# A change to a kernel

A Trainium2 kernel in raw Bass. Each change is traced through the code before it is run; then its result is given, and at the end why.

## The inputs

From the reference program:

~~~python
kernel_name = 'mk_seq_preln_d4_jaxref_r8_bd7ac8'
~~~

The reference program's inputs, by name, type and shape:

~~~text
L0_attn_hidden_states: float32 [8, 512, 128]
L0_attn_q_proj_w: float32 [128, 128]
L0_attn_k_proj_w: float32 [128, 128]
L0_attn_v_proj_w: float32 [128, 128]
L0_attn_b_proj_w: float32 [4, 128]
L0_attn_q_conv_w: float32 [128, 4]
L0_attn_k_conv_w: float32 [128, 4]
L0_attn_v_conv_w: float32 [128, 4]
L0_attn_fir_short_w: float32 [4, 32, 5]
L0_attn_fir_long_w: float32 [4, 32, 64]
L0_attn_fuse_w1: float32 [128, 144]
L0_attn_fuse_b1: float32 [128]
L0_attn_fuse_w2: float32 [4, 128]
L0_attn_fuse_b2: float32 [4]
L0_attn_logit_temp: float32 [1]
L0_attn_res_scale_short: float32 [1]
L0_attn_res_scale_long: float32 [1]
L0_attn_o_norm_w: float32 [32]
L0_attn_o_proj_w: float32 [128, 128]
L0_ffn_Wr: float32 [128, 8]
L0_ffn_br: float32 [8]
L0_ffn_W1: float32 [8, 128, 512]
L0_ffn_W2: float32 [8, 512, 128]
L1_attn_Wq: float32 [4, 128, 128]
L1_attn_Wk: float32 [4, 128, 128]
L1_attn_Wv: float32 [4, 128, 128]
L1_attn_Wo: float32 [4, 128, 128]
L1_attn_bo: float32 [4, 128]
L1_attn_ln1_g: float32 [4, 128]
L1_attn_ln1_b: float32 [4, 128]
L1_attn_W1: float32 [4, 128, 512]
L1_attn_b1: float32 [4, 512]
L1_attn_W2: float32 [4, 512, 128]
L1_attn_b2: float32 [4, 128]
L1_attn_ln2_g: float32 [4, 128]
L1_attn_ln2_b: float32 [4, 128]
L1_ffn_gate_w: float32 [8, 128]
L1_ffn_ln_gamma: float32 [128]
L1_ffn_ln_beta: float32 [128]
L1_ffn_fc1s: float32 [8, 512, 128]
L1_ffn_b1s: float32 [8, 512]
L1_ffn_fc2s: float32 [8, 128, 512]
L1_ffn_b2s: float32 [8, 128]
L2_attn_ln1_g: float32 [128]
L2_attn_ln1_b: float32 [128]
L2_attn_ln2_g: float32 [128]
L2_attn_ln2_b: float32 [128]
L2_attn_rms_in_w: float32 [128]
L2_attn_Wq: float32 [128, 128]
L2_attn_Wk: float32 [128, 128]
L2_attn_Wv: float32 [128, 256]
L2_attn_conv_q_w: float32 [128, 4]
L2_attn_conv_k_w: float32 [128, 4]
L2_attn_conv_v_w: float32 [256, 4]
L2_attn_Wa: float32 [128, 4]
L2_attn_dt_bias: float32 [4]
L2_attn_A_log: float32 [4]
L2_attn_Wb: float32 [128, 4]
L2_attn_Wg: float32 [128, 256]
L2_attn_o_norm_w: float32 [64]
L2_attn_Wo: float32 [256, 128]
L2_attn_W2: float32 [128, 128]
L2_attn_b2: float32 [128]
L2_ffn_wqkv: float32 [2, 128, 1536]
L2_ffn_q_scale: float32 [2, 64]
L2_ffn_k_scale: float32 [2, 64]
L2_ffn_wo: float32 [2, 512, 128]
L2_ffn_ln_g: float32 [2, 128]
L2_ffn_ln_b: float32 [2, 128]
L2_ffn_w1: float32 [2, 128, 682]
L2_ffn_b1: float32 [2, 682]
L2_ffn_w2: float32 [2, 341, 128]
L2_ffn_b2: float32 [2, 128]
L3_attn_W_write: float32 [128, 128]
L3_attn_W_read: float32 [128, 128]
L3_attn_decay: float32 []
L3_attn_log_alpha: float32 []
L3_ffn_Wgate: float32 [128, 8]
L3_ffn_bgate: float32 [8]
L3_ffn_W1: float32 [8, 128, 256]
L3_ffn_b1: float32 [8, 256]
L3_ffn_W2: float32 [8, 128, 256]
L3_ffn_b2: float32 [8, 256]
L3_ffn_Wg: float32 [8, 256, 256]
L3_ffn_bg: float32 [8, 256]
L3_ffn_Wl: float32 [8, 256, 256]
L3_ffn_bl: float32 [8, 256]
L3_ffn_W3: float32 [8, 256, 128]
L3_ffn_b3: float32 [8, 128]
~~~

## The kernel

This version passes the check below. Parts that the changes do not touch are left out, as marked.

~~~python
from contextlib import ExitStack
import numpy as np
import concourse.bass as bass
from concourse import mybir
F32, BF16 = mybir.dt.float32, mybir.dt.bfloat16
ALU = mybir.AluOpType
ACT = mybir.ActivationFunctionType
AX = mybir.AxisListType.X
P = 128
BATCH, SEQ, DIM = 8, 512, 128
TILES = SEQ // P
BANK = 512
LANES = 2
LANE_BANKS = 4
# ... lines 15 to 19 left out
class View:
    def __init__(self, steps, unit, strict):
        self.steps, self.unit, self.strict = steps, unit, strict
    def step(self, name=None):
        s = self.steps
        s.count += 1
        if name is not None:
            s.marks[self.unit, name] = s.count
        return s.sem, 1
    def mark(self, name):
        self.steps.marks[self.unit, name] = self.steps.count
    def at(self, name):
        if self.strict:
            return self.steps.sem, self.steps.marks[self.unit, name]
        return self.steps.sem, 1
    def last(self):
        return self.steps.sem, max(self.steps.count, 1)
class Note:
    def then_inc(self, sem, value):
        return self
# ... lines 40 to 45 left out
    def wait_ge(self, sem, value):
        if self.passed.get(sem.name, 0) < value:
            self.passed[sem.name] = value
            if self.real is not None:
                self.real.wait_ge(sem, value)
# ... lines 51 to 75 left out
        self.copy = real.copy if on else noted
# ... lines 77 to 91 left out
class Unit:
    def __init__(self, run, stage, b, before=None):
        self.b, self.lane, self.stage, self.before, self.after, self.previous = b, b % LANES, stage, before, None, None
# ... lines 95 to 97 left out
        self.rows, self.psum = slice(b * TILES, (b + 1) * TILES), run.psum[self.lane]
        self.pe, self.act, self.dve, self.pool = (View(run.steps[e, self.lane], (stage, b), run.strict)
                                                  for e in ("PE", "ACT", "DVE", "POOL"))
class Run:
    def __init__(self, nc, sems, marks, banks):
        on = nc is not None
        self.strict, self.banks, self.c = on, banks, None
# ... lines 105 to 122 left out
        for engine in (self.pe, self.act, self.dve, self.pool):
            self.meet(engine)
    def weights_landed(self, name):
        for engine in (self.pe, self.act, self.dve, self.pool):
# ... lines 127 to 165 left out
        tensor, at = piece[0], piece[1]
# ... lines 167 to 173 left out
    where, cols, at = {}, [], 0
# ... lines 175 to 183 left out
    def __init__(self, tensor, where, at=0):
        self.tensor, self.where, self.at = tensor, where, at
    def __call__(self, name, rows=None, cols=None):
        at, r, c = self.where[name]
# ... lines 188 to 239 left out
        self.tensor, self.where, at = tensor, {}, 0
# ... lines 241 to 277 left out
def turn(pe, u, c, bank, blocks, name, rows=P):
# ... lines 279 to 295 left out
    step = 1
# ... lines 297 to 339 left out
        for at in range(0, ROOM // P, BLANK_ROWS):
# ... lines 341 to 346 left out
        at = BATCH * TILES * picks
        self.chunk_row, self.chunk_expert = (run.indices[:, at + n * self.n:at + (n + 1) * self.n] for n in range(2))
        self.earlier, self.ones = (arena.take(P // 2).bitcast(BF16) for _ in range(2))
# ... lines 350 to 352 left out
        self.more, self.before = arena.take(EXPERTS, MOST_CHUNKS), arena.take(EXPERTS, EXPERTS)
# ... lines 354 to 466 left out
    rows, part, at = spread.rearrange("(t p) d -> p t d", p=P), Y.shape[1] // ROW_BUFFERS, []
# ... lines 468 to 472 left out
HEADS, DK = 4, 32
SMALL, QUARTERS = 32, 4
SMALL_LEVELS = 5
INVERTED = 2 * HEADS
# ... lines 477 to 481 left out
def every_head(mask):
    return mask.unsqueeze(1).broadcast_to([P, HEADS, P])
def every_chunk(mask):
    return mask.unsqueeze(1).broadcast_to([P, 2, P])
def pair_of(bank):
    return bank[:, :].rearrange("p (c a n) -> p c a n", c=2, a=2)
# ... lines 488 to 495 left out
def quarter(i):
    return slice(i * SMALL, (i + 1) * SMALL)
def half_of(g):
    return slice(2 * g * SMALL, 2 * (g + 1) * SMALL)
def delta_phases(pair):
    names = [f"score{pair}"]
# ... lines 502 to 507 left out
class Delta:
    def __init__(self, c, arena, dv, scaled):
        self.c, self.dv, self.width = c, dv, HEADS * dv
        self.NT, self.AT, self.X, self.XT, self.T1 = (arena.take(2, HEADS, P) for _ in range(5))
# ... lines 512 to 516 left out
        self.strict = arena.take(INVERTED, 2 * SMALL)
        self.strict_half = [self.strict[:, :, n * SMALL:(n + 1) * SMALL] for n in range(2)]
        self.part = blocks(whole(self.T1)[:, 0:small], SMALL)
        self.x_half, self.part_half = (blocks(whole(v)[:, 2 * small:], 2 * SMALL) for v in (self.X, self.T1))
        self.NT8, self.XT8 = (v.rearrange("p c h n -> p (c h) n") for v in (self.NT, self.XT))
        self.U = [arena.take(HEADS, dv) for _ in range(2)]
        self.S, self.gain = arena.take(HEADS * dv), arena.take(HEADS * dv)
        self.own = c(f"blocks{dv}")
        self.qS = arena.take(HEADS, dv) if scaled else None
    def score_pe(self, pe, u, pair, kT, kbq):
        for hh in range(HEADS):
# ... lines 528 to 532 left out
            made.then_inc(*u.pe.step(f"score{pair}_{hh}"))
        yield f"score{pair}"
    def start_dve(self, dve, u):
        dve.memset(self.XT, 0.0).then_inc(*u.dve.step())
        dve.memset(self.strict, 0.0).then_inc(*u.dve.step("strict_cleared"))
    def levels_pe(self, pe, u, pair, between):
        b = u.banks
        for n in range(1, SMALL_LEVELS):
            pe.wait_ge(*u.dve.at(f"x{pair}_{n - 1}"))
            if n == 1:
                pe.wait_ge(*u.act.at(f"strict{pair}"))
            for m in range(INVERTED):
                for g in map(half_of, range(2)):
                    made = pe.matmul(b[2][g, m * SMALL:(m + 1) * SMALL], self.strict[g, m, :], self.x[g, m, :])
# ... lines 547 to 551 left out
            for m in range(INVERTED):
                for q in map(quarter, range(QUARTERS)):
                    made = pe.matmul(packed(b[3][q, m * half:(m + 1) * half], n), self.part[q, m, :],
                                     odd_blocks(self.xt[q, m, :], n))
            made.then_inc(*u.pe.step(f"right{pair}_{n}"))
            next(between, None)
            yield f"right{pair}_{n}"
        pe.wait_ge(*u.dve.at(f"x{pair}_{SMALL_LEVELS - 1}"))
        for m in range(INVERTED):
            for i in (0, 2):
                made = pe.matmul(b[2][quarter(i + 1), m * SMALL:(m + 1) * SMALL], self.NT8[quarter(i), m, quarter(i + 1)],
                                 self.x[quarter(i), m, :])
        made.then_inc(*u.pe.step(f"left{pair}_5"))
        next(between, None)
        yield f"left{pair}_5"
        pe.wait_ge(*u.act.at(f"part{pair}_5"))
        pe.wait_ge(*u.dve.at(f"part{pair}_5"))
        for m in range(INVERTED):
            for i in (0, 2):
                made = pe.matmul(b[3][quarter(i), m * SMALL:(m + 1) * SMALL], self.part[quarter(i + 1), m, :],
                                 self.xt[quarter(i + 1), m, :])
        made.then_inc(*u.pe.step(f"right{pair}_5"))
        next(between, None)
        yield f"right{pair}_5"
        half = 2 * SMALL
        pe.wait_ge(*u.act.at(f"joined{pair}"))
        for m in range(INVERTED):
            made = pe.transpose(b[0][0:half, m * half:(m + 1) * half], self.XT8[0:half, m, 0:half],
                                self.c("ident", rows=(0, half), cols=(0, half)))
        made.then_inc(*u.pe.step(f"turned{pair}"))
        next(between, None)
        yield f"turn{pair}"
        pe.wait_ge(*u.act.at(f"x_half{pair}"))
        for m in range(INVERTED):
            made = pe.matmul(b[2][half:P, m * half:(m + 1) * half], self.NT8[0:half, m, half:P], self.x_half[0:half, m, :])
        made.then_inc(*u.pe.step(f"left{pair}_6"))
        next(between, None)
        yield f"left{pair}_6"
        pe.wait_ge(*u.act.at(f"part_half{pair}"))
        pe.wait_ge(*u.dve.at(f"joined{pair}"))
        for m in range(INVERTED):
            made = pe.matmul(b[3][0:half, m * half:(m + 1) * half], self.part_half[half:P, m, :], self.XT8[half:P, m, half:P])
# ... lines 594 to 602 stand in the diff
            yield f"left{pair}_{n}"
            yield f"right{pair}_{n}"
        act.wait_ge(*u.dve.at(f"xt{pair}_{SMALL_LEVELS - 1}"))
        for i in (0, 1):
            act.copy(self.XT8[quarter(i), :, quarter(i)], self.xt[quarter(i)]).then_inc(*u.act.step())
        act.wait_ge(*u.pe.at(f"left{pair}_5"))
        act.copy(self.part[quarter(1)], of_heads(b[2], INVERTED * SMALL, SMALL)[quarter(1)]).then_inc(*u.act.step(f"part{pair}_5"))
        for i in (2, 3):
            act.copy(self.XT8[quarter(i), :, quarter(i)], self.xt[quarter(i)]).then_inc(*u.act.step())
        yield f"left{pair}_5"
        act.wait_ge(*u.pe.at(f"right{pair}_5"))
        act.mul(self.XT8[quarter(0), :, quarter(1)], of_heads(b[3], INVERTED * SMALL, SMALL)[quarter(0)], -1.0).then_inc(
            *u.act.step(f"joined{pair}"))
        yield f"right{pair}_5"
        act.wait_ge(*u.pe.at(f"turned{pair}"))
        act.copy(self.x_half[0:half], of_heads(b[0], BANK, half)[0:half]).then_inc(*u.act.step(f"x_half{pair}"))
        yield f"turn{pair}"
        act.wait_ge(*u.pe.at(f"left{pair}_6"))
        act.copy(self.part_half[half:P], of_heads(b[2], BANK, half)[half:P]).then_inc(*u.act.step(f"part_half{pair}"))
        yield f"left{pair}_6"
        yield f"right{pair}_6"
    def level0_dve(self, dve, u, pair):
        dve.wait_ge(*u.act.at(f"strict{pair}"))
        dve.tensor_tensor(self.part, *self.strict_half, ALU.add).then_inc(*u.dve.step())
        dve.wait_ge(*u.dve.last())
        dve.tensor_tensor(self.part, self.part, per_tile(self.c("small0"), INVERTED), ALU.mult).then_inc(*u.dve.step())
        dve.wait_ge(*u.dve.last())
        dve.tensor_tensor(self.xt, per_tile(self.c("small_ident"), INVERTED), self.part, ALU.subtract).then_inc(*u.dve.step())
        dve.wait_ge(*u.dve.last())
        dve.transpose(self.x_columns, self.xt_columns).then_inc(*u.dve.step(f"x{pair}_0"))
    def levels_dve(self, dve, u, pair, between):
        b, half = u.banks, 2 * SMALL
        for n in range(1, SMALL_LEVELS):
            next(between, None)
            dve.wait_ge(*u.pe.at(f"left{pair}_{n}"))
            dve.tensor_tensor(self.part, of_heads(b[2], INVERTED * SMALL, SMALL), per_tile(self.c(f"small{n}"), INVERTED),
                              ALU.mult).then_inc(*u.dve.step(f"part{pair}_{n}"))
            yield f"left{pair}_{n}"
            next(between, None)
            dve.wait_ge(*u.pe.at(f"right{pair}_{n}"))
# ... lines 643 to 651 left out
        dve.tensor_copy(self.part[quarter(3)], of_heads(b[2], INVERTED * SMALL, SMALL)[quarter(3)]).then_inc(
# ... lines 653 to 656 left out
        dve.tensor_scalar(self.XT8[quarter(2), :, quarter(3)], of_heads(b[3], INVERTED * SMALL, SMALL)[quarter(2)], -1.0, None,
# ... lines 658 to 668 left out
    def wt_pe(self, pe, u, pair, kbe):
        for j in range(2):
            pe.wait_ge(*u.dve.at(f"whole{pair}"))
            for hh in range(HEADS):
# ... lines 673 to 680 left out
    def values_pe(self, pe, u, j, vb):
        bank, dv = u.banks[1], self.dv
        pe.matmul(bank[:, 0:self.width], self.WT[:, j, :], self.S, start=True, stop=False)
        for hh in range(HEADS):
            made = pe.matmul(bank[:, hh * dv:(hh + 1) * dv], self.XT[:, j, hh, :], vb[:, hh, :], start=False,
                             stop=hh == HEADS - 1)
# ... lines 687 to 694 left out
L0_ATTN_GROUPS = TILES * HEADS
def layout_l0_attn(w):
    bc = lambda v: np.broadcast_to(np.reshape(v, (1, -1)), (P, np.size(v)))
    stat_w = np.zeros((HEADS, 32, P), np.float32)
    stat_w[:, :L0_ATTN_STATS, :] = w["fuse_w1"][:, DIM:].T[None]
    return [("q", w["q_proj_w"].T), ("k", w["k_proj_w"].T), ("v", w["v_proj_w"].T), ("beta", w["b_proj_w"].T),
# ... lines 701 to 705 left out
            ("o_norm", np.tile(w["o_norm_w"], HEADS)[:, None]), ("o", w["o_proj_w"].T),
# ... lines 707 to 715 left out
class L0AttnLane:
    def __init__(self, c, arena, vT, shortT, vearly, vrow):
# ... lines 718 to 720 left out
        self.before = {name: arena.take(L0_ATTN_CONV - 1 + SEQ) for name in "qkv"}
        self.stat_rows = arena.take(TILES, HEADS, 32)
        self.z, self.zT = arena.take(TILES, P), arena.take(SEQ)
        self.qrow, self.krow, self.vb, self.kb, self.drow, self.kT = (arena.take(TILES, P) for _ in range(6))
        self.kbq, self.beta = arena.take(TILES, 2, P), arena.take(TILES, HEADS)
# ... lines 726 to 736 left out
class L0Attn:
# ... lines 738 to 770 left out
        act.activation(self.low, self.low, ACT.Exp).then_inc(*u.act.step("temp_exp"))
        act.wait_ge(*u.dve.at("temp_rest"))
        act.activation(self.temp_inv, self.one_more, ACT.Ln).then_inc(*u.act.step("temp_log"))
    def pe(self, pe, u):
        m, b, w, c = self.lanes[u.lane], u.banks, self.w, self.c
        d = m.delta
        yield "stats"
        pe.wait_ge(*u.dve.at("rows"))
        turn(pe, u, c, b[0], tiles_of(m.z), "z_turned")
        yield "features"
        pe.wait_ge(*u.act.at("zT"))
        for n, name in enumerate("vkq"):
            pe.matmul(b[1 + n][:, :], w(name), m.zT).then_inc(*u.pe.step(name))
        for t in range(TILES):
            made = pe.matmul(b[0][:, t * HEADS:(t + 1) * HEADS], m.zT[:, cols_of(t)], w("beta"))
        made.then_inc(*u.pe.step("beta"))
        yield "project"
        yield "convolve"
        for n, name in enumerate("vkq"):
            pe.wait_ge(*u.act.at(f"{name}_shaped"))
            turn(pe, u, c, b[1 + n], columns_of(m.shaped[name]), f"{name}_rows")
        turn(pe, u, c, b[0], [m.vT[:, t * P:(t + 1) * P] for t in range(TILES)], "v_early")
        yield "rows"
        pe.wait_ge(*u.act.at("v_early"))
        pe.wait_ge(*u.act.at("q_rows"))
        pe.matmul(b[3][:, :], w("fuse_hidden"), m.zT).then_inc(*u.pe.step("held"))
        pe.wait_ge(*u.dve.at("ready"))
        pe.wait_ge(*u.act.at("beta"))
        turn(pe, u, c, b[0], tiles_of(m.krow), "kT")
        turn(pe, u, c, b[1], tiles_of(m.kb), "kbT")
        turn(pe, u, c, b[2], tiles_of(m.qrow), "qT")
        yield "keys"
        if u.lane == 0:
            self.products = self.products_pe(pe, u)
        products = self.products
        for pair in range(CHUNKS // 2):
            if pair == 0:
                pe.wait_ge(*u.act.at("keyed"))
                pe.wait_ge(*u.act.at("held"))
            else:
# ... lines 811 to 816 stand in the diff
                chunk = 2 * pair + j
                pe.wait_ge(*u.act.at(f"wt_moved{pair}"))
                if chunk > 0:
                    pe.wait_ge(*u.dve.at(f"state{chunk - 1}"))
                    pe.wait_ge(*u.act.at(f"got{chunk - 1}"))
                else:
                    pe.wait_ge(*u.dve.at("cleared"))
                    pe.wait_ge(*self.first(u).dve.at("filtered"))
                d.values_pe(pe, u, j, chunk_heads(m.vb, chunk)).then_inc(*u.pe.step(f"u{chunk}"))
                pe.matmul(b[2][:, 0:P], m.kbq[:, chunk, 1, :], d.S, start=True, stop=False)
                yield f"u{chunk}"
                pe.wait_ge(*u.act.at(f"values{chunk}"))
                pe.matmul(b[3][:, 0:P], m.krow[:, chunk, :], all_heads(d.U[j])).then_inc(*u.pe.step(f"added{chunk}"))
                for hh in range(HEADS):
                    made = pe.matmul(b[2][:, hh * DK:(hh + 1) * DK], d.AT[:, j, hh, :], d.U[j][:, hh, :], start=False,
                                     stop=hh == HEADS - 1)
                made.then_inc(*u.pe.step(f"out{chunk}"))
                yield f"out{chunk}"
        pe.wait_ge(*u.dve.at(f"state{CHUNKS - 1}"))
        turn(pe, u, c, b[0], columns_of(m.shortT), "short_rows")
        yield "branches"
        yield "squares"
        pe.wait_ge(*u.act.at("lengths"))
        pe.wait_ge(*u.act.at(f"got{CHUNKS - 1}"))
        turn(pe, u, c, b[2], [m.stat_rows[:, t].rearrange("p h c -> p (h c)") for t in range(TILES)], "statT")
        yield "statistics"
        pe.wait_ge(*u.act.at("statT"))
        for hh in range(HEADS):
            part = (DK * hh, DK * hh + DK)
            pe.matmul(b[hh][:, :], w("fuse_stats", rows=part), m.shortT[part[0]:part[1], :]).then_inc(*u.pe.step(f"gate{hh}"))
        yield "gate"
        for hh in range(HEADS):
            pe.wait_ge(*u.act.at(f"hidden{hh}"))
            made = pe.matmul(b[0][DK * hh:DK * hh + DK, :], w("fuse_w2"), m.hidden[hh])
        made.then_inc(*u.pe.step("logit_rows"))
        yield "hidden"
        pe.wait_ge(*u.act.at("logit_rows"))
        turn(pe, u, c, b[1], columns_of(m.shortT), "logits")
        yield "logits"
        yield "softmax"
# ... lines 857 to 860 left out
        pe.wait_ge(*u.act.at("oT"))
        for t in range(TILES):
            made = pe.matmul(b[1][:, cols_of(t)], m.longT[:, cols_of(t)], w("o"))
        made.then_inc(*u.pe.step("projected"))
        yield "end"
    def act(self, act, u):
        m, b, w = self.lanes[u.lane], u.banks, self.w
        d = m.delta
        yield "stats"
        act.wait_ge(*u.pe.at("z_turned"))
        act.copy(m.zT, b[0][:, :]).then_inc(*u.act.step("zT"))
        yield "features"
        for n, name in enumerate("vkq"):
            act.wait_ge(*u.pe.at(name))
            act.copy(m.before[name][:, L0_ATTN_CONV - 1:], b[1 + n][:, :]).then_inc(*u.act.step(f"{name}_moved"))
        act.wait_ge(*u.pe.at("beta"))
        act.activation(m.beta, b[0][:, 0:L0_ATTN_GROUPS].rearrange("p (t h) -> p t h", h=HEADS), ACT.Sigmoid).then_inc(
            *u.act.step("beta"))
        yield "project"
        for name in "vkq":
            act.wait_ge(*u.dve.at(f"{name}_convolved"))
            act.activation(m.shaped[name], m.conv[name], ACT.Silu).then_inc(*u.act.step(f"{name}_shaped"))
        yield "convolve"
        for n, name in enumerate("vkq"):
            act.wait_ge(*u.pe.at(f"{name}_rows"))
            act.copy(flat(m.rows[name]), b[1 + n][:, :]).then_inc(*u.act.step(f"{name}_rows"))
        act.wait_ge(*u.pe.at("v_early"))
        act.copy(flat(m.vearly), b[0][:, :]).then_inc(*u.act.step("v_early"))
        act.wait_ge(*u.act.last())
        act.activation(flat(m.vb), flat(m.krow), ACT.Square).then_inc(*u.act.step("k_squares"))
        act.activation(flat(m.kb), flat(m.qrow), ACT.Square).then_inc(*u.act.step("q_squares"))
        act.wait_ge(*u.dve.at("sums"))
        act.activation(m.rn, m.ss, ACT.Sqrt).then_inc(*u.act.step("norms"))
        yield "rows"
        act.wait_ge(*u.pe.at("kT"))
        act.copy(flat(m.kT), b[0][:, :]).then_inc(*u.act.step("kT"))
        for n, name in enumerate(("kbT", "qT")):
            act.wait_ge(*u.pe.at(name))
            act.copy(m.kbq[:, :, n, :], by_tile(b[1 + n])).then_inc(*u.act.step("keyed"))
        act.wait_ge(*u.pe.at("held"))
# ... lines 901 to 911 stand in the diff
            for chunk in (2 * pair, 2 * pair + 1):
                d.values_act(act, u, chunk)
                yield f"u{chunk}"
                act.wait_ge(*u.pe.at(f"out{chunk}"))
                act.copy(chunk_heads(m.drow, chunk), of_heads(b[2], P, DK)).then_inc(*u.act.step(f"got{chunk}"))
                yield f"out{chunk}"
        act.wait_ge(*u.pe.at("short_rows"))
        act.copy(flat(m.qrow), b[0][:, :]).then_inc(*u.act.step("short_rows"))
        yield "branches"
        act.wait_ge(*u.act.last())
        act.wait_ge(*self.first(u).dve.at("filtered"))
        for n, src in enumerate(m.branches):
            act.activation(m.squares[n], flat(src), ACT.Square).then_inc(*u.act.step(f"squares{n}"))
        act.wait_ge(*u.dve.at("statistics"))
        act.activation(m.lengths, m.lengths, ACT.Sqrt).then_inc(*u.act.step("lengths"))
        yield "squares"
        act.wait_ge(*u.pe.at("statT"))
        act.copy(m.shortT, b[2][:, :]).then_inc(*u.act.step("statT"))
        yield "statistics"
        for hh in range(HEADS):
            act.wait_ge(*u.dve.at(f"summed{hh}"))
            act.activation(m.hidden[hh], m.hidden[hh], ACT.Gelu).then_inc(*u.act.step(f"hidden{hh}"))
        yield "gate"
        act.wait_ge(*u.pe.at("logit_rows"))
        act.copy(m.shortT, b[0][:, :]).then_inc(*u.act.step("logit_rows"))
        yield "hidden"
        act.wait_ge(*u.dve.at("centred"))
        act.activation(m.logits, m.logits, ACT.Exp, scale=self.temp_inv).then_inc(*u.act.step("powers"))
        yield "logits"
        act.wait_ge(*u.dve.at("mixed"))
        act.activation(m.squares[0], flat(m.qrow), ACT.Square).then_inc(*u.act.step("mixed_squares"))
        yield "softmax"
        act.wait_ge(*u.dve.at("mixed_sums"))
        act.activation(m.ss[:, 1, :], m.ss[:, 0, :], ACT.Sqrt).then_inc(*u.act.step("mixed_norms"))
        yield "mix"
        act.wait_ge(*u.pe.at("oT"))
        act.activation(m.longT, b[0][:, :], ACT.Identity, scale=w("o_norm")).then_inc(*u.act.step("oT"))
        yield "out"
        yield "end"
    def first(self, u):
# ... lines 952 to 957 left out
        for at in range(0, P, L0_ATTN_GROUP):
# ... lines 959 to 980 left out
        for _ in range(L0_ATTN_WAIT):
# ... lines 982 to 987 left out
                for a in range(2):
                    rows = self.lrows[a * L0_ATTN_LONG:(a + 1) * L0_ATTN_LONG, :, :, hh * DK:(hh + 1) * DK]
                    dve.tensor_copy(rows, made[:, a]).then_inc(*u.dve.step("filtered"))
                yield
    def dve(self, dve, u):
        m, b, w, c, x = self.lanes[u.lane], u.banks, self.w, self.c, self.X[:, u.rows, :]
        d = m.delta
        norm_stats(dve, u, x, m.norm, LN_EPS, "shifted")
        yield "stats"
        norm_rows(dve, u, x, m.z, m.norm, "root", "rows")
        yield "features"
        yield "project"
        for name in "vkq":
            dve.wait_ge(*u.act.at(f"{name}_moved"))
            src, dst = m.before[name], m.conv[name]
            dve.tensor_scalar(dst, src[:, 0:SEQ], w(f"{name}_conv", cols=(0, 1)), None, ALU.mult).then_inc(*u.dve.step())
            for j in range(1, L0_ATTN_CONV):
                dve.wait_ge(*u.dve.last())
                dve.scalar_tensor_tensor(dst, src[:, j:j + SEQ], w(f"{name}_conv", cols=(j, j + 1)), dst, ALU.mult,
                                         ALU.add).then_inc(*u.dve.step(f"{name}_convolved"))
        yield "convolve"
        dve.wait_ge(*u.act.at("k_squares"))
        dve.tensor_reduce(m.ss[:, 0, :], heads_of(m.vb), AX, ALU.add).then_inc(*u.dve.step())
        dve.wait_ge(*u.act.at("q_squares"))
        dve.tensor_reduce(m.ss[:, 1, :], heads_of(m.kb), AX, ALU.add).then_inc(*u.dve.step("sums"))
        by_beta = over(m.beta.rearrange("p t h -> p (t h)"), DK)
        dve.wait_ge(*u.dve.last())
        dve.tensor_tensor(heads_of(m.vb), heads_of(m.vrow), by_beta, ALU.mult).then_inc(*u.dve.step("vb"))
        dve.wait_ge(*u.act.at("norms"))
        dve.reciprocal(m.rn, m.rn).then_inc(*u.dve.step())
        dve.wait_ge(*u.dve.last())
        dve.tensor_tensor(heads_of(m.krow), heads_of(m.krow), over(m.rn[:, 0, :], DK), ALU.mult).then_inc(*u.dve.step())
        dve.tensor_tensor(heads_of(m.qrow), heads_of(m.qrow), over(m.rn[:, 1, :], DK), ALU.mult).then_inc(*u.dve.step())
        dve.wait_ge(*u.dve.last())
        dve.tensor_tensor(heads_of(m.kb), heads_of(m.krow), by_beta, ALU.mult).then_inc(*u.dve.step("ready"))
        yield "rows"
        dve.memset(d.S, 0.0).then_inc(*u.dve.step("cleared"))
        if u.lane == 0:
            self.filters = self.filters_dve(dve, u)
        filters = self.filters
# ... lines 1028 to 1034 stand in the diff
            yield f"score{pair}"
            yield from d.levels_dve(dve, u, pair, filters)
            yield f"wt{pair}"
            for chunk in (2 * pair, 2 * pair + 1):
                yield f"u{chunk}"
                dve.wait_ge(*u.pe.at(f"added{chunk}"))
                dve.tensor_tensor(d.gain, b[3][:, 0:P], d.own, ALU.mult).then_inc(*u.dve.step())
                dve.wait_ge(*u.dve.last())
                dve.tensor_tensor(d.S, d.S, d.gain, ALU.add).then_inc(*u.dve.step(f"state{chunk}"))
                yield f"out{chunk}"
        for _ in filters:
            pass
        yield "branches"
        self.statistics_dve(dve, u)
        yield "squares"
        yield "statistics"
        dve.wait_ge(*u.act.at("held"))
        for hh in range(HEADS):
            dve.wait_ge(*u.pe.at(f"gate{hh}"))
            dve.tensor_tensor(m.hidden[hh], b[hh][:, :], m.zT, ALU.add).then_inc(*u.dve.step(f"summed{hh}"))
        yield "gate"
        yield "hidden"
        dve.wait_ge(*u.pe.at("logits"))
        dve.tensor_tensor(m.logits, b[1][:, :].rearrange("p (g c) -> p g c", c=DK)[:, :, 0:4],
                          per_tile(w("fuse_b2"), L0_ATTN_GROUPS), ALU.add).then_inc(*u.dve.step())
        dve.wait_ge(*u.dve.last())
        dve.tensor_reduce(m.most, m.logits, AX, ALU.max).then_inc(*u.dve.step())
        dve.wait_ge(*u.dve.last())
        dve.tensor_tensor(m.logits, m.logits, over(m.most, 4), ALU.subtract).then_inc(*u.dve.step("centred"))
        yield "logits"
        self.mix_dve(dve, u)
        yield "softmax"
        m1, m2 = m.ss[:, 0, :], m.ss[:, 1, :]
        dve.wait_ge(*u.act.at("mixed_squares"))
        dve.tensor_reduce(m1, heads_of(m.vb), AX, ALU.add).then_inc(*u.dve.step())
        dve.wait_ge(*u.dve.last())
        dve.tensor_scalar(m1, m1, 1.0 / DK, 1e-5, ALU.mult, ALU.add).then_inc(*u.dve.step("mixed_sums"))
        yield "mix"
        dve.wait_ge(*u.act.at("mixed_norms"))
        dve.reciprocal(m2, m2).then_inc(*u.dve.step())
# ... lines 1075 to 1129 left out
        for pair in range(CHUNKS // 2):
# ... lines 1131 to 1245 left out
        logits, at = self.logits[:, u.half, :], self.sort.where[:, 0, u.half]
# ... lines 1247 to 1341 left out
    for n, at in enumerate(back_sp(run.sp, run, run.drams["spread"], Y)):
# ... lines 1343 to 1412 left out
class L1Attn:
# ... lines 1414 to 1426 left out
    def pe(self, pe, u):
# ... lines 1428 to 1436 left out
        for pair, bank in enumerate((b[3], b[0])):
# ... lines 1438 to 1442 left out
        for r in range(2):
# ... lines 1444 to 1450 left out
            yield f"scores{r}"
# ... lines 1452 to 1501 left out
    def scores_pe(self, pe, u, r):
        m, b = self.lanes[u.lane], u.banks
        for hh in range(L1_ATTN_LOCAL):
            pe.matmul(b[hh][:, :], self.masks("ident"), self.masks("later" if r else "first"), start=True, stop=False)
        for j in range(2):
            t = 2 * r + j
            for hh in range(L1_ATTN_LOCAL):
                part, lo = slice(32 * hh, 32 * hh + 32), 0 if t else P
                pe.matmul(b[hh][:, 2 * j * P + lo:2 * (j + 1) * P], m.qT[part, cols_of(t)],
                          m.kT[part, t * P - P + lo:(t + 1) * P], start=False, stop=j == 1).then_inc(*u.pe.step(f"scores{r}_{hh}"))
# ... lines 1512 to 1514 left out
        for hh in range(L1_ATTN_LOCAL):
            pe.matmul(b[hh][:, 0:3 * P], self.masks("ident"), self.masks("turned"), start=True, stop=False)
        for hh in range(L1_ATTN_LOCAL):
# ... lines 1518 to 1520 left out
        for hh in range(L1_ATTN_LOCAL):
# ... lines 1522 to 1556 left out
    def act(self, act, u):
# ... lines 1558 to 1566 left out
        for pair, bank in enumerate((b[3], b[0])):
# ... lines 1568 to 1574 left out
        for r in range(2):
            yield f"scores{r}"
# ... lines 1577 to 1606 left out
    def dve(self, dve, u):
# ... lines 1608 to 1612 left out
        for pair, bank in enumerate((b[3], b[0])):
# ... lines 1614 to 1627 left out
        for r in range(2):
            if r == 0:
                self.features_dve(dve, u)
            for hh in range(L1_ATTN_LOCAL):
                dve.wait_ge(*u.pe.at(f"scores{r}_{hh}"))
                dve.tensor_reduce(m.top[r][:, :, hh, L1_ATTN_HD], b[hh][:, :].rearrange("p (t c) -> p t c", t=2), AX, ALU.max,
                                  negate=True).then_inc(*u.dve.step(f"top{r}"))
            yield f"scores{r}"
# ... lines 1636 to 1709 left out
    def pool(self, pool, u):
# ... lines 1711 to 1718 left out
        for r in range(2):
            for phase in ("scores", "top", "turned", "attend"):
# ... lines 1721 to 1764 left out
class L1Entry:
    def __init__(self, run, w, arena, X, rows, scores):
        self.run, self.c, self.w, self.X, self.rows, self.scores = run, run.c, w, X, rows, scores
# ... lines 1768 to 1782 left out
    def act(self, act, u):
# ... lines 1784 to 1791 left out
        if u.before:
            act.wait_ge(*u.before.dve.at("scores"))
# ... lines 1794 to 1797 left out
    def dve(self, dve, u):
# ... lines 1799 to 1812 left out
        dve.tensor_scalar(self.scores[:, :, u.rows], m.tanh.rearrange("p t e -> p e t"), 1.0, 0.5, ALU.add, ALU.mult).then_inc(
            *u.dve.step("scores"))
# ... lines 1815 to 1825 left out
    def store_sp(self, sp, units):
        run, by_row = self.run, lambda dram: dram.rearrange("(t p) c -> p t c", p=P)
        for u in units:
            sp.wait_ge(*u.dve.at("y"))
            sp.wait_ge(*u.dve.at("scores"))
# ... lines 1831 to 1833 left out
class L1Choice:
    def __init__(self, run, w, arena, scores):
        self.c, self.w, self.scores, self.banks = run.c, w, scores, run.banks
# ... lines 1837 to 1840 left out
        self.earlier, self.ones = (arena.take(P // 2).bitcast(BF16) for _ in range(2))
# ... lines 1842 to 1865 left out
    def dve(self, dve, u, entered):
        b, scores, above = self.banks, self.scores, self.above
        for one in entered:
            dve.wait_ge(*one.dve.at("scores"))
        thirds = lambda v: v.rearrange("p (k e) -> p k e", e=EXPERTS)
        for n in range(L1_FFN_BITS // 2):
# ... lines 1872 to 1876 left out
            for k in range(3):
                at = slice(k * EXPERTS, (k + 1) * EXPERTS)
                dve.tensor_tensor(self.flags[:, at, :], scores, over(self.cand[:, at], L1_FFN_ALL), ALU.is_ge).then_inc(*u.dve.step())
# ... lines 1880 to 1889 left out
        dve.tensor_tensor(by_expert(0), scores, over(self.thr, L1_FFN_ALL), ALU.is_gt).then_inc(*u.dve.step())
        dve.tensor_tensor(by_expert(1), scores, over(self.thr, L1_FFN_ALL), ALU.is_equal).then_inc(*u.dve.step("equal"))
# ... lines 1892 to 2049 left out
def stage_l1_ffn(run, w, arena, X):
    rows, scores, whole = arena.take(L1_FFN_ALL, L1_FFN_ROW), arena.take(EXPERTS, L1_FFN_ALL), Unit(run, "l1_choice", 0)
    entry, batches = L1Entry(run, w, arena, X, rows, scores), units_of(run, ["l1_entry"])
    choice = L1Choice(run, w, arena, scores)
# ... lines 2054 to 2074 left out
L2_ATTN_VAL = HEADS * L2_ATTN_DV
L2_ATTN_GROUPS = TILES * HEADS
# ... lines 2077 to 2085 left out
class L2AttnLane:
    def __init__(self, c, arena):
        self.norm, self.delta = Norm(arena), Delta(c, arena, L2_ATTN_DV, True)
        self.before = [arena.take(L2_ATTN_CONV - 1 + SEQ) for _ in range(2)]
# ... lines 2090 to 2093 left out
        self.gt, self.gtm = arena.take(2, HEADS, P), arena.take(2, HEADS, P)
        self.conv = [all_heads(v) for v in (self.gt[:, 0], self.gt[:, 1], self.gtm[:, 0], self.gtm[:, 1])]
        self.steps = [self.a, self.delta.T1[:, 0]]
        self.beta, self.g, self.log = (arena.take(TILES, HEADS) for _ in range(3))
        self.low, self.one_more, self.rest = (arena.take(TILES, HEADS) for _ in range(3))
# ... lines 2099 to 2104 left out
class L2Attn:
    def __init__(self, run, w, arena, X):
        self.run, self.c, self.w, self.X = run, run.c, w, X
        self.rate = arena.take(HEADS)
# ... lines 2109 to 2118 left out
    def pe(self, pe, u):
# ... lines 2120 to 2166 left out
        for pair in range(CHUNKS // 2):
# ... lines 2168 to 2177 left out
            for j in range(2):
# ... lines 2179 to 2191 left out
                for hh in range(HEADS):
# ... lines 2193 to 2214 left out
    def act(self, act, u):
# ... lines 2216 to 2227 left out
        act.activation(m.beta, ab[:, :, HEADS:8], ACT.Sigmoid).then_inc(*u.act.step("beta"))
# ... lines 2229 to 2235 left out
        act.activation(m.log, m.one_more, ACT.Ln).then_inc(*u.act.step("rate_log"))
        for n in (2, 3):
            act.wait_ge(*u.pe.at(f"project{n}"))
            act.wait_ge(*u.dve.at(f"convolved{n - 2}"))
            act.copy(m.before[n - 2][:, L2_ATTN_CONV - 1:], b[n][:, :]).then_inc(*u.act.step(f"moved{n}"))
        for n in range(2):
            act.wait_ge(*u.pe.at(f"gate{n}"))
            act.activation(m.gates[:, 2 * n:2 * n + 2, :], b[n][:, :].rearrange("p (t n) -> p t n", n=L2_ATTN_VAL),
                           ACT.Silu).then_inc(*u.act.step(f"gate{n}"))
        for n in range(4):
            act.wait_ge(*u.dve.at(f"convolved{n}"))
            act.activation(m.conv[n], m.conv[n], ACT.Silu).then_inc(*u.act.step(f"shaped{n}"))
        yield "convolve"
        act.wait_ge(*u.pe.at("decays"))
        act.activation(m.dec, b[2][:, 0:2 * L2_ATTN_GROUPS + TILES], ACT.Exp).then_inc(*u.act.step("decays"))
        yield "decays"
        for n in range(2):
            act.wait_ge(*u.pe.at(f"rows{2 + n}"))
            act.copy(m.vrow[:, :, n * P:(n + 1) * P], by_tile(b[n])).then_inc(*u.act.step(f"v_rows{n}"))
        for n, dst in enumerate((m.qrow, m.krow)):
            act.wait_ge(*u.pe.at(f"rows{n}"))
            act.copy(flat(dst), b[2 + n][:, :]).then_inc(*u.act.step(f"rows{n}"))
        act.wait_ge(*u.act.last())
        act.activation(m.kb, m.qrow, ACT.Square).then_inc(*u.act.step("squares0"))
        act.activation(m.kT, m.krow, ACT.Square).then_inc(*u.act.step("squares1"))
        act.wait_ge(*u.dve.at("sums"))
        act.activation(m.rn, m.ss, ACT.Sqrt).then_inc(*u.act.step("norms"))
        yield "rows"
        act.wait_ge(*u.pe.at("kT"))
        act.copy(flat(m.kT), b[0][:, :]).then_inc(*u.act.step("kT"))
        for n, name in enumerate(("kbT", "qT")):
            act.wait_ge(*u.pe.at(name))
            act.copy(m.kbq[:, :, n, :], by_tile(b[1 + n])).then_inc(*u.act.step("keyed"))
        yield "keys"
        for pair in range(CHUNKS // 2):
            for j in range(2):
                act.wait_ge(*u.pe.at(f"between{pair}_{j}"))
                if pair > 0:
                    act.wait_ge(*u.dve.at(f"x{pair - 1}_0"))
# ... lines 2275 to 2281 stand in the diff
            for chunk in (2 * pair, 2 * pair + 1):
                d.values_act(act, u, chunk)
                yield f"u{chunk}"
                yield f"out{chunk}"
        act.wait_ge(*u.dve.at(f"got{CHUNKS - 1}"))
        act.activation(m.vrow, m.orow, ACT.Square).then_inc(*u.act.step("out_squares"))
        act.wait_ge(*u.dve.at("out_sums"))
        act.activation(m.rn[:, 0, :], m.ss[:, 0, :], ACT.Sqrt).then_inc(*u.act.step("out_norms"))
        yield "squares"
        for n in range(2):
            act.wait_ge(*u.pe.at(f"oT{n}"))
            act.activation(m.conv[n], b[n][:, :], ACT.Identity, scale=w("o_norm")).then_inc(*u.act.step(f"oT{n}"))
        yield "out rows"
        yield "out"
        act.wait_ge(*u.pe.at("a2_turned"))
        act.activation(m.hT, b[3][:, :], ACT.Identity, bias=w("ln2_b"), scale=w("ln2_g")).then_inc(*u.act.step("hT2"))
        yield "norm"
        act.wait_ge(*u.dve.at("biased2"))
        act.activation(m.a, m.a, ACT.Gelu).then_inc(*u.act.step("gelu"))
        yield "end"
    def convolve_dve(self, dve, u, n):
        m, w = self.lanes[u.lane], self.w
        taps, src, dst = L2_ATTN_CONVS[n][2], m.before[n % 2], m.conv[n]
        dve.wait_ge(*u.act.at(f"moved{n}"))
        dve.tensor_scalar(dst, src[:, 0:SEQ], w(taps, cols=(0, 1)), None, ALU.mult).then_inc(*u.dve.step())
        for j in range(1, L2_ATTN_CONV):
            dve.wait_ge(*u.dve.last())
            dve.scalar_tensor_tensor(dst, src[:, j:j + SEQ], w(taps, cols=(j, j + 1)), dst, ALU.mult, ALU.add).then_inc(
                *u.dve.step(f"convolved{n}"))
    def dve(self, dve, u):
        m, b, w, c, x = self.lanes[u.lane], u.banks, self.w, self.c, self.X[:, u.rows, :]
        d = m.delta
        norm_stats(dve, u, x, m.norm, LN_EPS, "shifted")
        yield "stats"
        norm_rows(dve, u, x, m.z, m.norm, "root", "rows")
        dve.wait_ge(*u.dve.last())
        norm_stats(dve, u, m.z, m.norm, LN_EPS, "shifted_again")
        yield "again"
        norm_rows(dve, u, m.z, m.a, m.norm, "root_again", "a")
# ... lines 2321 to 2334 left out
        dve.tensor_tensor(m.g, ab[:, :, 0:HEADS], per_tile(w("dt"), TILES), ALU.add).then_inc(*u.dve.step("biased"))
# ... lines 2336 to 2351 left out
        dve.tensor_tensor(m.g, m.g, per_tile(self.rate, TILES), ALU.mult).then_inc(*u.dve.step())
        dve.wait_ge(*u.dve.last())
        dve.tensor_copy(m.wide.rearrange("p (g d) -> p g d", d=DK), over(m.gflat, DK)).then_inc(*u.dve.step("wide"))
        self.convolve_dve(dve, u, 2)
        self.convolve_dve(dve, u, 3)
        yield "convolve"
        yield "decays"
        for n, squares in enumerate((m.kb, m.kT)):
            dve.wait_ge(*u.act.at(f"squares{n}"))
            dve.tensor_reduce(m.ss[:, n, :], heads_of(squares), AX, ALU.add).then_inc(*u.dve.step())
            dve.wait_ge(*u.dve.last())
            factor = float(DK) if n == 0 else 1.0
            dve.tensor_scalar(m.ss[:, n, :], m.ss[:, n, :], factor, factor * 1e-6, ALU.mult, ALU.add).then_inc(
                *u.dve.step("sums"))
        dve.wait_ge(*u.act.at("v_rows1"))
        dve.tensor_tensor(heads_of(m.vrow, L2_ATTN_DV), heads_of(m.vrow, L2_ATTN_DV), over(m.by_beta, L2_ATTN_DV),
                          ALU.mult).then_inc(*u.dve.step())
        dve.wait_ge(*u.act.at("norms"))
        dve.reciprocal(m.rn, m.rn).then_inc(*u.dve.step())
        dve.wait_ge(*u.dve.last())
        dve.tensor_tensor(heads_of(m.krow), heads_of(m.krow), over(m.rn[:, 1, :], DK), ALU.mult).then_inc(*u.dve.step())
        dve.tensor_tensor(heads_of(m.qrow), heads_of(m.qrow), over(m.rn[:, 0, :], DK), ALU.mult).then_inc(*u.dve.step())
        dve.wait_ge(*u.dve.last())
        dve.tensor_tensor(heads_of(m.kb), heads_of(m.krow), over(m.by_beta, DK), ALU.mult).then_inc(*u.dve.step("ready"))
        yield "rows"
        dve.memset(d.S, 0.0).then_inc(*u.dve.step("cleared"))
        dve.wait_ge(*u.act.at("keyed"))
        dve.tensor_tensor(heads_of(m.kb), heads_of(m.kb), over(m.from_start, DK), ALU.mult).then_inc(*u.dve.step())
        dve.tensor_tensor(heads_of(m.krow), heads_of(m.krow), over(m.to_end, DK), ALU.mult).then_inc(*u.dve.step("weighed"))
        yield "keys"
        for pair in range(CHUNKS // 2):
            for j in range(2):
                dve.tensor_tensor(m.steps[j].rearrange("p t n -> p t n"), every_head(c("tri_incl")),
                                  over(m.g[:, 2 * pair + j, :], P), ALU.mult).then_inc(*u.dve.step(f"steps{pair}_{j}"))
            for j in range(2):
                dve.wait_ge(*u.act.at(f"between{pair}_{j}"))
                dve.tensor_tensor(m.gtm[:, j], m.gt[:, j], every_head(c("tri_incl")), ALU.mult).then_inc(*u.dve.step())
            dve.wait_ge(*u.dve.last())
            yield f"between{pair}"
            for hh in range(HEADS):
# ... lines 2392 to 2397 stand in the diff
            d.level0_dve(dve, u, pair)
            yield f"score{pair}"
            yield from d.levels_dve(dve, u, pair, iter(()))
            yield f"wt{pair}"
            for chunk in (2 * pair, 2 * pair + 1):
                dve.wait_ge(*u.pe.at(f"carried{chunk}"))
                dve.wait_ge(*u.dve.last())
                dve.tensor_tensor(d.qS, of_heads(b[2], d.width, d.dv), over(m.from_start[:, chunk * HEADS:(chunk + 1) * HEADS], d.dv),
                                  ALU.mult).then_inc(*u.dve.step())
                yield f"u{chunk}"
                dve.wait_ge(*u.pe.at(f"added{chunk}"))
                dve.tensor_tensor(d.gain, b[3][:, 0:d.width], d.own, ALU.mult).then_inc(*u.dve.step())
                dve.wait_ge(*u.dve.last())
                dve.scalar_tensor_tensor(d.S, d.S, m.whole[:, chunk:chunk + 1], d.gain, ALU.mult, ALU.add).then_inc(
                    *u.dve.step(f"state{chunk}"))
                dve.wait_ge(*u.pe.at(f"out{chunk}"))
                dve.tensor_tensor(chunk_heads(m.orow, chunk, d.dv), d.qS, of_heads(b[0], d.width, d.dv), ALU.add).then_inc(
                    *u.dve.step(f"got{chunk}"))
                yield f"out{chunk}"
        dve.wait_ge(*u.act.at("out_squares"))
        dve.tensor_reduce(m.ss[:, 0, :], heads_of(m.vrow, L2_ATTN_DV), AX, ALU.add).then_inc(*u.dve.step())
        dve.wait_ge(*u.dve.last())
        dve.tensor_scalar(m.ss[:, 0, :], m.ss[:, 0, :], 1.0 / L2_ATTN_DV, 1e-6, ALU.mult, ALU.add).then_inc(
            *u.dve.step("out_sums"))
        dve.tensor_tensor(m.orow, m.orow, m.gates, ALU.mult).then_inc(*u.dve.step())
        dve.wait_ge(*u.act.at("out_norms"))
        dve.reciprocal(m.rn[:, 0, :], m.rn[:, 0, :]).then_inc(*u.dve.step())
        dve.wait_ge(*u.dve.last())
        dve.tensor_tensor(heads_of(m.orow, L2_ATTN_DV), heads_of(m.orow, L2_ATTN_DV), over(m.rn[:, 0, :], L2_ATTN_DV),
                          ALU.mult).then_inc(*u.dve.step("normed"))
        yield "squares"
        yield "out rows"
        dve.wait_ge(*u.pe.at("projected"))
        dve.tensor_tensor(m.z, m.z, by_tile(b[2]), ALU.add).then_inc(*u.dve.step())
        dve.wait_ge(*u.dve.last())
        norm_stats(dve, u, m.z, m.norm, LN_EPS, "shifted2")
        yield "out"
        norm_rows(dve, u, m.z, m.a, m.norm, "root2", "a2")
        yield "norm"
        dve.wait_ge(*u.pe.at("forward"))
# ... lines 2438 to 2455 left out
        for pair in range(CHUNKS // 2):
# ... lines 2457 to 2516 left out
class L2Ffn:
# ... lines 2518 to 2546 left out
    def pe(self, pe, u):
# ... lines 2548 to 2572 left out
        yield "scores"
# ... lines 2574 to 2615 left out
    def scores_pe(self, pe, u, t, group):
        m = self.lanes[u.lane]
        at, lo = self.keys_of(t)
        both = [bank[:, 0:2 * (L2_FFN_SPAN - lo)].rearrange("p (j c) -> p j c", j=2) for bank in u.banks[0:2]]
        for side in range(2):
            pe.matmul(both[side], self.masks("ident"), per_tile(self.masks("band")[:, lo:L2_FFN_SPAN], 2), start=True, stop=False)
        for j in range(2):
            for side in range(2):
                part = slice(64 * side, 64 * side + 64)
                pe.matmul(both[side][:, j, :], m.qT[part, 2 * group + j, cols_of(t)], m.kT[part, 2 * group + j, at],
                          start=False, stop=j == 1).then_inc(*u.pe.step(f"scores{t}_{group}_{side}"))
# ... lines 2627 to 2651 left out
    def act(self, act, u):
# ... lines 2653 to 2670 left out
        yield "scores"
# ... lines 2672 to 2713 left out
    def dve(self, dve, u):
# ... lines 2715 to 2742 left out
        yield "scores"
# ... lines 2744 to 2794 left out
    def softmax_dve(self, dve, u, t, group):
        m, lo = self.lanes[u.lane], self.keys_of(t)[1]
        span = L2_FFN_SPAN - lo
        for side in range(2):
            dve.wait_ge(*u.pe.at(f"scores{t}_{group}_{side}"))
# ... lines 2800 to 2805 left out
    def pool(self, pool, u):
# ... lines 2807 to 2814 left out
        yield "scores"
# ... lines 2816 to 2977 left out
        at, n = L3_FFN_PARTS[name]
# ... lines 2979 to 2995 left out
        self.high, self.both = arena.take(HALF), arena.take(HALF)
# ... lines 2997 to 3072 left out
        at, n = L3_FFN_PARTS[name]
# ... lines 3074 to 3086 left out
        for name, bank in (("two", b[2]), ("one", b[1])):
# ... lines 3088 to 3092 left out
        for name, bank in (("gate", b[0]), ("lin", b[1])):
# ... lines 3094 to 3194 left out
    for n, (_, _, stage) in enumerate(STAGES):
# ... lines 3196 to 3206 left out
def build(nc, x, consts, consts_at, packs, places, drams):
    ctx = ExitStack()
    with ctx:
        def sbuf(name, columns):
            return ctx.enter_context(nc.sbuf_tensor(name, [P, columns], F32))
        psum = [ctx.enter_context(nc.psum_tensor(f"banks_lane{lane}", [P, LANE_BANKS * BANK], F32)) for lane in range(LANES)]
        banks = [psum[b // LANE_BANKS][:, (b % LANE_BANKS) * BANK:(b % LANE_BANKS + 1) * BANK] for b in range(8)]
# ... lines 3214 to 3230 left out
        for engines in (None, nc):
            run = Run(engines, sems, marks, banks)
            run.c, run.psum, run.masks = Weights(C, consts_at), psum, Masks(masks)
# ... lines 3234 to 3239 left out
    for prefix, layout, _ in STAGES:
        own = {k[len(prefix):]: np.asarray(v) for k, v in inputs.items() if k.startswith(prefix)}
        a, at = pack(layout(own))
# ... lines 3243 to 3266 left out
~~~

## The check

Each version is built for the chip and then run in the instruction-level simulator with its race detector on. The run must end, and the outputs must be finite and agree with the reference within bounds. A version can fail by a data race, a semaphore race, a deadlock, NaN or inf, wrong values, a read of memory that it has not written, or a refusal by the build. The simulator fills memory that was never written with NaN and refuses most reads of bytes that still belong to an earlier tile.

## Change 1, to the kernel above

~~~diff
--- before.py
+++ after.py
@@ -594,9 +594,10 @@
         made.then_inc(*u.pe.step(f"right{pair}_6"))
         next(between, None)
         yield f"right{pair}_6"
-    def strict_act(self, act, u, pair):
+    def strict_act(self, act, u, pair, scores):
         for i in range(QUARTERS):
-            act.copy(self.strict_half[i % 2][quarter(i)], self.NT8[quarter(i), :, quarter(i)]).then_inc(*u.act.step(f"strict{pair}"))
+            act.copy(self.strict_half[i % 2][quarter(i)].rearrange("p (c h) n -> p c h n", h=HEADS),
+                     scores[quarter(i), :, :, quarter(i)]).then_inc(*u.act.step(f"strict{pair}"))
     def levels_act(self, act, u, pair):
         b, half = u.banks, 2 * SMALL
         for n in range(1, SMALL_LEVELS):
@@ -811,6 +812,7 @@
                 pe.wait_ge(*u.act.at("got1"))
                 pe.wait_ge(*u.dve.at("state1"))
             yield from d.score_pe(pe, u, pair, m.kT, m.kbq)
+            pe.wait_ge(*u.act.at(f"nt{pair}"))
             yield from d.levels_pe(pe, u, pair, products)
             yield from d.wt_pe(pe, u, pair, m.kb)
             for j in range(2):
@@ -901,11 +903,10 @@
         act.activation(m.zT, b[3][:, :], ACT.Identity, bias=w("fuse_b1")).then_inc(*u.act.step("held"))
         yield "keys"
         for pair in range(CHUNKS // 2):
-            for hh in range(HEADS):
-                act.wait_ge(*u.pe.at(f"score{pair}_{hh}"))
-                act.copy(d.NT[:, :, hh, :], pair_of(b[hh])[:, :, 0, :]).then_inc(*u.act.step(f"nt{pair}_{hh}"))
-            act.wait_ge(*u.act.last())
-            d.strict_act(act, u, pair)
+            act.wait_ge(*u.pe.at(f"score{pair}_{HEADS - 1}"))
+            d.strict_act(act, u, pair, u.psum[:, :].rearrange("p (h c a n) -> p c h a n", h=HEADS, c=2, a=2)[:, :, :, 0, :])
+            for hh in (2, 3, 0, 1):
+                act.copy(d.NT[:, :, hh, :], pair_of(b[hh])[:, :, 0, :]).then_inc(*u.act.step(f"nt{pair}"))
             yield f"score{pair}"
             yield from d.levels_act(act, u, pair)
             yield from d.wt_act(act, u, pair)
@@ -1028,7 +1029,7 @@
         yield "keys"
         for pair in range(CHUNKS // 2):
             for hh in range(HEADS):
-                dve.wait_ge(*u.act.at(f"nt{pair}_{hh}"))
+                dve.wait_ge(*u.pe.at(f"score{pair}_{hh}"))
                 dve.tensor_tensor(d.AT[:, :, hh, :], pair_of(b[hh])[:, :, 1, :], every_chunk(c("tri_incl")),
                                   ALU.mult).then_inc(*u.dve.step())
             d.level0_dve(dve, u, pair)
@@ -2275,7 +2276,7 @@
                 act.activation(all_heads(m.gt[:, j]), b[2 + j][:, :], ACT.Exp).then_inc(*u.act.step(f"between{pair}_{j}"))
             yield f"between{pair}"
             act.wait_ge(*u.dve.at(f"nt{pair}"))
-            d.strict_act(act, u, pair)
+            d.strict_act(act, u, pair, d.NT)
             yield f"score{pair}"
             yield from d.levels_act(act, u, pair)
             yield from d.wt_act(act, u, pair)
@@ -2392,6 +2393,7 @@
                 dve.wait_ge(*u.pe.at(f"score{pair}_{hh}"))
                 dve.tensor_tensor(d.NT[:, :, hh, :], pair_of(b[hh])[:, :, 0, :], m.gt[:, :, hh, :], ALU.mult).then_inc(
                     *u.dve.step(f"nt{pair}"))
+            for hh in range(HEADS):
                 dve.tensor_tensor(d.AT[:, :, hh, :], pair_of(b[hh])[:, :, 1, :], m.gtm[:, :, hh, :], ALU.mult).then_inc(
                     *u.dve.step())
             dve.wait_ge(*u.dve.last())
~~~

### Trace

1. The hunks, in order.
- `strict_act` takes a new argument `scores` and reads `scores[quarter(i), :, :, quarter(i)]` in place of `NT8`; the destination `strict_half[i % 2]` is viewed as `p c h n`.
- `L0Attn.pe`: a new `pe.wait_ge(*u.act.at(f"nt{pair}"))` between `score_pe` and `levels_pe`.
- `L0Attn.act`: one wait on `score{pair}_3`; `strict_act` now reads `u.psum`, all four lane banks; the `NT` copies follow in order 2, 3, 0, 1 under one mark `nt{pair}`; `act.wait_ge(*u.act.last())` is removed.
- `L0Attn.dve`: the `AT` products wait on PE mark `score{pair}_{hh}` in place of ACT mark `nt{pair}_{hh}`.
- `L2Attn.act`: passes `d.NT` as `scores`.
- `L2Attn.dve`: the `NT` and `AT` products are split into two loops.

2. Shapes in `strict_act`. `strict` is `[P, 8, 64]`, a half is `[P, 8, 32]`, and the rearranged quarter is `[32, 2, 4, 32]`. The lane tensor has 4 × 512 = 2048 columns; with h=4, c=2, a=2 that gives n = 2048/16 = 128. Head h starts at column 512h, which is bank h, and inside the bank the layout `c a n` equals `pair_of`. Slot a=0 gives `[P, 2, 4, 128]`, and the quarter is `[32, 2, 4, 32]`. `NT8` has index `(c h)`, so element m = 4c + h lands where it did before. In L0 `NT` was a plain copy of that slot, so the values are unchanged. ScalarE may read PSUM and partitions come from dim 0. Whether `u.banks` equals the banks of `u.psum` in order is set in lines left out. In L2, `d.NT` is `[P, 2, 4, 128]` and names the same bytes as `NT8`. Shapes and values agree.

3. Marks. `View.step(name)` overwrites `marks[unit, name]` at each call, so ACT `nt{pair}` ends as the count of the fourth copy (hh=1). If ACT's lane count is A before the pair: the strict copies give A+1..A+4 (`strict{pair}` = A+4), the `NT` copies give A+5..A+8 (`nt{pair}` = A+8). The only printed user of the old names `nt{pair}_{hh}` was the DVE wait, which is replaced. Marks live per engine, so DVE's `nt{pair}` in L2 is a separate entry.

4. Is PE's write ordered before the new ACT reads? With PE count S before the pair, `score{pair}_0..3` are S+1..S+4. ACT waits for S+4. The Trainium skill, page "TensorE: Matmul & The Clock Gate", states that matmuls end in program order, so banks 0 to 3 are complete at S+4. All eight ACT reads come after that wait.

5. The removed `act.wait_ge(*u.act.last())` guarded the read of `NT8` just written by ACT. `strict_act` in L0 no longer reads `NT`, so that read-after-write is gone with it.

6. Does PE overwrite a bank that is still being read? `levels_pe` first writes `b[2]` after `dve.at("x{pair}_0")`, and now after A+8, which covers ACT's copies. DVE's `AT` reads precede `level0_dve`, whose chain of `dve.last()` waits ends at `x{pair}_0`. The later PE reads of `NT8` at `left{pair}_5` and `left{pair}_6` also stand behind A+8. This side is closed by the new PE wait.

7. What ordered ACT and DVE on one bank before? ACT copied `pair_of(b[hh])[:, :, 0, :]` and marked `nt{pair}_{hh}`; DVE waited on that mark, then read `pair_of(b[hh])[:, :, 1, :]`. ACT never returned to bank hh in that phase, as `strict_act` read SBUF. So per bank the order was PE write, ACT read, DVE read.

8. What orders them now? Pair 0 by hand:
- DVE hh=0: waits PE ≥ S+1, reads bank 0, columns 128..255 and 384..511, partitions 0..127.
- DVE hh=1, 2: wait S+2, S+3, read banks 1 and 2.
- DVE hh=3: waits S+4, reads bank 3, all four quadrants.
- ACT: waits S+4; strict copy i=0 reads partitions 0..31 of banks 0 to 3, columns 0..31 and 256..287; i=1..3 read the other quadrants of all four banks; then whole-partition reads of banks 2, 3, 0, 1.

ACT's waits in this stretch name only PE. DVE's waits name only PE until `dve.wait_ge(*u.act.at(f"strict{pair}"))` in `level0_dve`, which stands after all four `AT` products. That line orders ACT's strict copies before later DVE work, not against the `AT` reads. All of these lines are printed.

9. Can a `yield` or an earlier mark supply the order? In both engines the whole stretch lies between `yield "keys"` and `yield f"score{pair}"`. Earlier waits by ACT on DVE marks (`sums` for pair 0, the `xt` mark for pair 1) are on counts before the `AT` products. The other lane uses its own semaphores, `run.steps[e, self.lane]`, and a wait on them cannot be shown to sit inside this stretch. DVE's read of bank 3 and ACT's first strict copy are both released by the same value S+4. Nothing lies between them.

10. Are two reads of disjoint columns harmless? The Trainium skill, page "PSUM — Partial Sum Buffer", states that any two engines on one bank and quadrant at once collide, a ScalarE read with a VectorE read included, and also at disjoint columns. Strict copy 0 and DVE's hh=3 product share bank 3, quadrant 0. The order 2, 3, 0, 1 of the `NT` copies changes timing only and adds no edge; the `NT` copy of bank 3 is just as unordered against DVE's `AT` read of it. This is a PSUM bank conflict, repeated for pair 1 with the same lines.

11. L2. DVE now writes all four `NT` heads, marks `nt{pair}` at the fourth, then does the `AT` products without a fresh wait; the waits on `score{pair}_0..3` were already passed in the first loop. ACT waits on `nt{pair}` and reads `d.NT` in SBUF, so it does not touch the banks DVE still reads. `dve.wait_ge(*u.dve.last())` follows before `level0_dve`. No fault appears in this part.

12. Deadlock? ACT reaches A+8 with only the wait on S+4, which PE issues before its new wait. How the phase driver interleaves the two lanes is left out; within a unit no cycle forms.

13. Weighing. Shapes, values, marks and the PE edges hold. The unordered pair of step 8 exists on every schedule, since no semaphore joins ACT's and DVE's reads of banks 0 to 3. It should be met at the first `score0` phase of L0 attention, ahead of anything in L2. A refusal of the four-bank PSUM operand by the build is possible but unsupported by the printed lines; the Trainium skill, page "Advanced Engine Details and Errata", says one instruction may read several banks. The forecast is a data race, as a PSUM bank conflict between ScalarE and VectorE.

Verdict before the run: it fails with a data race (chance of passing: 12 in 100).

### Result

The version failed with a data race.

~~~text
PsumBankConflict: PSUM bank conflict (core 0): DVE READ(banks_lane0) and the earlier Activation READ(banks_lane0) both use PSUM bank 0, partitions 0-31, and nothing orders them: the earlier instruction is Activation instruction #43 and engine DVE is only synchronized with Activation instructions through #36.
Prior Instruction I-6392 : ACT TensorCopy out=[dt.float32@weights_0_set+3904:[[8224, 128], [512, 2], [1, 128]]] in=[dt.float32@banks_lane0_set:[[2048, 128], [256, 2], [1, 128]]]  update:S[done_ACT_lane0]++1
Current Instruction I-7460 : DVE TensorTensor wait:S[done_PE_lane0]>=14 out=[dt.float32@weights_0_set+4928:[[8224, 128], [512, 2], [1, 128]]] in=[dt.float32@banks_lane0_set+128:[[2048, 128], [256, 2], [1, 128]], dt.float32@constants_set+323:[[3081, 128], [0, 2], [1, 128]]] op=AluOpType.mult  update:S[done_DVE_lane0]++1
~~~

## Trying a fix

Steps 8 and 10 found this. ACT #43 is the bank 0 `NT` copy, A+7 with A=36; DVE's hh=0 `AT` product waits only for PE 14, S+1, and knows ACT through #36. The DVE wait must name ACT's final `nt{pair}`, #44, after every strict read too.

~~~diff
--- before.py
+++ after.py
@@ -1030,5 +1030,5 @@
         for pair in range(CHUNKS // 2):
             for hh in range(HEADS):
-                dve.wait_ge(*u.pe.at(f"score{pair}_{hh}"))
+                dve.wait_ge(*u.act.at(f"nt{pair}"))
                 dve.tensor_tensor(d.AT[:, :, hh, :], pair_of(b[hh])[:, :, 1, :], every_chunk(c("tri_incl")),
                                   ALU.mult).then_inc(*u.dve.step())
~~~

Every `AT` read now follows all eight ACT reads of banks 0 to 3, and through ACT's wait on `score{pair}_3` it also follows PE's writes. `x{pair}_0` still follows the `AT` reads, so PE's reuse of the banks stays ordered. ACT reaches A+8 without needing DVE's products, so no cycle forms. The remaining risk is a hidden fault in left-out lines or in the L2 split, which looks sound. Chance of passing: 88 in 100.

The patched version passed the check.

The run confirms the ordering wait; no chip ran the patched version. It cures the fault, L0's direct PSUM reads kept, with more order than needed. "The DVE wait must name ACT's final `nt{pair}`" is too strong: `hh=0` needs only A+7, and banks 2 and 3 are free at A+5 and A+6. "A+7 with A=36" also mixes two counts: the message numbers Activation instructions, while step 3's A is a count on one lane's semaphore. The distance of seven from #36 to #43 fits the bank 0 copy, but 36 is not shown to be that lane's count. What the patch gives up is the overlap of DVE's `AT` read of one bank with ACT's reads of other banks.

## Why change 1 failed

The rule comes from the Trainium skill, page "PSUM — Partial Sum Buffer": two engines must not use one bank and quadrant at once, even for reads of disjoint columns.

Before the change, `dve.wait_ge(*u.act.at(f"nt{pair}_{hh}"))` put VectorE's read after ScalarE's, bank by bank. By that page, a chip would report a collision whenever the two overlap in time, and the colliding reads would mostly return wrong data (not run).

The trace in hindsight. Steps 7 to 10 decided it, and they hold.

Step 10 led with bank 3 and strict copy 0; the message names bank 0 and the `NT` copy, both listed in step 8.

The first result settles step 13's doubt: the build accepted the four-bank operand. The patched version keeps that operand, the new PE wait and the L2 loop split, and it passed, which supports steps 2, 6, 11 and 12 for the whole. Steps 2, 9 and 12 rested partly on left-out lines (`u.banks`, the phase driver). The trace named no second fault, and none appeared.

To carry over. When a wait on another reader's mark is replaced by a wait on the PSUM producer, list every bank and quadrant that ScalarE and VectorE both read or write in that stretch. The accesses of the two engines to each shared one still need an order by semaphores, direct or through another engine, even for reads of disjoint columns.
